# A change to a kernel

A Trainium2 kernel in raw Bass for eight cores. Each change is traced through the code before it is run; then its result is given, and at the end why.

## The inputs

From the reference program:

~~~python
kernel_name = 'mk_prb_d1_jaxref_1024_963ab6'
def setup_inputs(seed: int = 0):
    np.random.seed(seed)
    _w = jnp.asarray
    def _L0_attn_setup():
        import jax, jax.numpy as jnp
        import numpy as np
        D_MODEL = 1024
        N_HEADS = 16
        WINDOW = 128
        N_GLOBAL = 1
        DILATION = 1
        B, T = (2, 2048)
        def _combined_mask(T, window, dilation, n_global):
            rows = jnp.arange(T)[:, None]
            cols = jnp.arange(T)[None, :]
            diff = rows - cols
            local = (cols <= rows) & (diff <= window * dilation) & (diff % dilation == 0)
            g = min(n_global, T)
            glob = (rows < g) | (cols < g)
            return local | glob
        key = jax.random.key(seed)
        ks = jax.random.split(key, 9)
        s = 0.02
        return {'x': jax.random.normal(ks[0], (B, T, D_MODEL), jnp.float32), 'Wq': jax.random.normal(ks[1], (D_MODEL, D_MODEL), jnp.float32) * s, 'bq': jnp.zeros((D_MODEL,), jnp.float32), 'Wk': jax.random.normal(ks[2], (D_MODEL, D_MODEL), jnp.float32) * s, 'bk': jnp.zeros((D_MODEL,), jnp.float32), 'Wv': jax.random.normal(ks[3], (D_MODEL, D_MODEL), jnp.float32) * s, 'bv': jnp.zeros((D_MODEL,), jnp.float32), 'Wo': jax.random.normal(ks[4], (D_MODEL, D_MODEL), jnp.float32) * s, 'bo': jnp.zeros((D_MODEL,), jnp.float32)}
    _L0_attn_in = _L0_attn_setup()
    def _L0_ffn_setup():
        import jax, jax.numpy as jnp
        import numpy as np
        DIM = 1024
        EXPERT_DIM = 2048
        N_EXPERTS = 2
        B, T = (4, 2048)
        key = jax.random.key(seed)
        ks = jax.random.split(key, 10)
        s = 0.02
        return {'x': jax.random.normal(ks[0], (B, T, DIM), dtype=jnp.float32), 'W_router': jax.random.normal(ks[1], (DIM, N_EXPERTS), dtype=jnp.float32) * s, 'router_bias': jnp.zeros((N_EXPERTS,), dtype=jnp.float32), 'Wg': jax.random.normal(ks[2], (N_EXPERTS, DIM, EXPERT_DIM), dtype=jnp.float32) * s, 'Wu': jax.random.normal(ks[3], (N_EXPERTS, DIM, EXPERT_DIM), dtype=jnp.float32) * s, 'Wd': jax.random.normal(ks[4], (N_EXPERTS, EXPERT_DIM, DIM), dtype=jnp.float32) * s, 'Sg': jax.random.normal(ks[5], (DIM, EXPERT_DIM), dtype=jnp.float32) * s, 'Su': jax.random.normal(ks[6], (DIM, EXPERT_DIM), dtype=jnp.float32) * s, 'Sd': jax.random.normal(ks[7], (EXPERT_DIM, DIM), dtype=jnp.float32) * s}
    _L0_ffn_in = _L0_ffn_setup()
    _d = {
        "L0_attn_x": _L0_attn_in["x"],
        "L0_attn_Wq": _L0_attn_in["Wq"],
        "L0_attn_bq": _L0_attn_in["bq"],
        "L0_attn_Wk": _L0_attn_in["Wk"],
        "L0_attn_bk": _L0_attn_in["bk"],
        "L0_attn_Wv": _L0_attn_in["Wv"],
        "L0_attn_bv": _L0_attn_in["bv"],
        "L0_attn_Wo": _L0_attn_in["Wo"],
        "L0_attn_bo": _L0_attn_in["bo"],
        "L0_ffn_W_router": _L0_ffn_in["W_router"],
        "L0_ffn_router_bias": _L0_ffn_in["router_bias"],
        "L0_ffn_Wg": _L0_ffn_in["Wg"],
        "L0_ffn_Wu": _L0_ffn_in["Wu"],
        "L0_ffn_Wd": _L0_ffn_in["Wd"],
        "L0_ffn_Sg": _L0_ffn_in["Sg"],
        "L0_ffn_Su": _L0_ffn_in["Su"],
        "L0_ffn_Sd": _L0_ffn_in["Sd"],
    }
    _x0 = _d["L0_attn_x"]
    _d["L0_attn_x"] = jax.random.normal(jax.random.fold_in(jax.random.key(seed), 1), (8, 2048, 1024), dtype=_x0.dtype)
    del _x0
    return _d
~~~

## The kernel

This version passes the check below. Parts that the changes do not touch are left out, as marked.

~~~python
import numpy as np
import concourse.bass as bass
import concourse.mybir as mybir
from concourse.bass_utils import run_bass_kernel_spmd
F32 = mybir.dt.float32
BF16 = mybir.dt.bfloat16
I32 = mybir.dt.int32
AF = mybir.ActivationFunctionType
ALU = mybir.AluOpType
T = 2048
D = 1024
NH = 16
NP = NH // 2
F = 2048
NE = 2
EPS = 1e-5
# ... lines 17 to 22 stand in the diff
GSLOTS = 256
NS = T + 128
NTS = NS // 128
NJ = 2 * NTS
NZ, NY = 6, 4
LAST_N = 16 * NG - 1
GB = (5, 0, 1, 2)
UB = (6, 3, 4, 7)
DB = (5, 6, 0, 3)
TWO_ONES = 1.0 + 0x3F80 / 2.0 ** 23
class Signal:
    def __init__(self, nc, name, known):
        self.sem = nc.alloc_semaphore(name)
        self.name = name
# ... lines 37 to 39 left out
    def tick(self, *event, by=1):
        self.value += by
        self.now[event] = self.value
        return by
    def at(self, *event):
        if self.known is None:
            return 1
        return self.known[self.name][event]
# ... lines 48 to 82 left out
def emit(nc, known):
    signals = []
    def signal(name):
        signals.append(Signal(nc, name, known))
        return signals[-1]
    def dram(n, sh, dt=F32, kind="ExternalInput"):
        return nc.dram_tensor(n, sh, dt, kind=kind).ap()
    dx = dram("x", [T, D])
    dWqk = dram("Wqk", [NP, 128, 2048])
    dWv = dram("Wv", [2, 128, 4096])
    dWo = dram("Wo", [2, 128, 4096])
    dbv = dram("bv", [1, D])
    dbo = dram("bo", [1, D])
# ... lines 96 to 99 left out
    dcst = dram("cst", [128, 119])
    dtri = dram("tri", [128, 128])
    dmask = dram("mask", [128, 1024])
    dident = dram("ident", [128, 128])
    dout = dram("out", [T, D], F32, "ExternalOutput")
    dxn = dram("xns", [T, D], BF16, "Internal")
# ... lines 106 to 110 left out
    def part(t, lo, shape, dt=None):
        dt = dt or BF16
        n = int(np.prod(shape))
        size = 4 if dt == F32 else 2
        v = t[:, lo // 2:lo // 2 + n * size // 2]
        if dt == F32:
            v = v.bitcast(F32)
        if len(shape) == 2:
            v = v.rearrange("p (a b) -> p a b", a=shape[0])
        elif len(shape) == 3:
            v = v.rearrange("p (a b c) -> p a b c", a=shape[0], b=shape[1])
        return v
    xr = S("xr", [128, 16384], BF16)
    hTr = S("hT", [128, 32768], BF16)
    a0, a1 = S("a0", [128, 8192], BF16), S("a1", [128, 8192], BF16)
    e0, e1 = S("e0", [128, 4096], BF16), S("e1", [128, 4096], BF16)
    e2, e3 = S("e2", [128, 8192], BF16), S("e3", [128, 8192], BF16)
    gur = S("gur", [128, 8192], BF16)
    misc = S("misc", [128, 6144], BF16)
    xnT = part(xr, 0, [8, T])
# ... lines 131 to 138 stand in the diff
    Kp = [part(e2, 4096 * i, [T]) for i in range(2)]
    wqk = [part(e2, 8192 + 4096 * i, [2, 8, 128]) for i in range(2)]
    E0 = [part(e3, 4096 * i, [T]) for i in range(2)]
    V0 = part(e3, 8192, [NP, 2, 128])
    ust = [part(e0, 0, [T], F32), part(e2, 8192, [T], F32)]
    wo = [part(e0, 0, [8, 512]), part(e1, 0, [8, 512])]
# ... lines 145 to 150 stand in the diff
    mask = part(misc, 7168, [2, 512])
    bob = part(misc, 0, [D], F32)
    xst = [part(misc, 4096 + 2048 * i, [512], F32) for i in range(2)]
    sto = [part(misc, 8192 + 2048 * i, [512], F32) for i in range(2)]
    xs7 = part(xr, 0, [7, NS])
    xsl = part(gur, 0, [NS])
    nat = [part(gur, 4608 + 2048 * i, [D]) for i in range(2)]
    hr = [part(hTr, 2 * NS * f, [NS]) for f in range(15)] + [part(a0, 0, [NS])]
    raw = [e0, e2[:, 0:4096]]
    sel = [part(e2, 8192 + 4096 * i, [2048]) for i in range(2)] + [part(e1, 4096 * i, [2048]) for i in range(2)]
    draw = [[e3, a1], [e2, gur]]
    dsel = [[part(gur, 4608, [4096]), part(a0, 4608, [4096])]] + [
        [part(xr, 16384 * i, [4096]), part(xr, 16384 * i + 8192, [4096])] for i in range(2)]
    zrow = [part(misc, 2048 * i, [512], F32) for i in range(NZ)]
    yout = [part(e0, 2048 * i, [512], F32) for i in range(NY)]
    tri = part(e3, 12288, [128])
    onesb = part(e3, 12544, [128])
    padi = part(e3, 13120, [34], F32).bitcast(I32)
    pay = part(e3, 13264, [32], F32).bitcast(I32).rearrange("p (a b) -> p a b", a=16)
    slotf = part(e3, 13392, [2, 16], F32)
    sloti = part(e3, 13520, [16], F32).bitcast(I32)
    h0b = part(e3, 13584, [16])
# ... lines 173 to 180 left out
    ident = S("ident_s", [128, 128], BF16)
    P0 = part(misc, 11264, [16, 32])
    row0 = K0z
    cst = S("cst_s", [128, 119], F32)
    wrs = cst[:, 85:101].rearrange("p (t e) -> p t e", t=8)
    rbs, bqk = cst[:, 101:103], cst[:, 103:119]
    wrd = S("wrd", [128, 8], F32)
    wrHL = S("wrHL", [128, 8, 2], BF16)
    thr = S("thr", [128, 1], F32)
    stat = S("stat", [128, 4, 16], F32)
    dhl = S("dhl", [128, 16, 2], F32)
    rtr = S("rtr", [128, 6, 16], F32)
    kons = S("kons", [128, 1], F32)
    den0 = S("den0", [128, 16], F32)
# ... lines 195 to 208 stand in the diff
    pad_out, slot_out, slot_in = signal("pad_out"), signal("slot_out"), signal("slot_in")
    nat_in = [signal("nat_in0"), signal("nat_in1")]
    raw_in = [signal("raw_in0"), signal("raw_in1")]
    draw_in = [signal("draw_in0"), signal("draw_in1")]
# ... lines 213 to 218 stand in the diff
    fill_mm, fill_act, fill_vec = signal("fill_mm"), signal("fill_act"), signal("fill_vec")
    k0_vec = signal("k0_vec")
    sc_mm, exp_act = signal("sc_mm"), signal("exp_act")
    msk_vec, msk_pool = signal("msk_vec"), signal("msk_pool")
    pv_mm, den_act, nrm_vec = signal("pv_mm"), signal("den_act"), signal("nrm_vec")
    o0_mm, o0_vec = signal("o0_mm"), signal("o0_vec")
    g_mm, g_act = signal("g_mm"), signal("g_act")
    u_mm, u_vec = signal("u_mm"), signal("u_vec")
    d_mm, d_vec = signal("d_mm"), signal("d_vec")
    xb_pool = signal("xb_pool")
    slot_vec = signal("slot_vec")
    xs_mm, xs_act = signal("xs_mm"), signal("xs_act")
    sel_vec, sel_act = signal("sel_vec"), signal("sel_act")
    dsel_act, dsel_vec = signal("dsel_act"), signal("dsel_vec")
    rg_mm, ru_mm, rg_act, ru_vec = signal("rg_mm"), signal("ru_mm"), signal("rg_act"), signal("ru_vec")
    rd_mm, rd_vec = signal("rd_mm"), signal("rd_vec")
# ... lines 235 to 240 left out
    def xs(td, lo, hi):
        return xs7[:, td, lo:hi] if td < 7 else xsl[:, lo:hi]
# ... lines 243 to 247 left out
        return dh, t, dh * NG + t // 2
    def last_tile(d):
        dh, g = divmod(d, NG)
        return NTS * dh + min(2 * g + 1, NTS - 1)
    def down_copy(d):
        return dsel[0] if d == 0 else dsel[1 + d % 2]
    def down_copy_before(d):
        return None if d < 3 else last_tile(d - 2)
    def by_quarter(t):
        return t[:, :].rearrange("p (q c) -> p q c", q=2)
    def v_dst(nt, ih):
        return V[:, nt, 768 * ih:768 * ih + 768].rearrange("p (a b) -> p a b", a=4)
    def tensor_program(pe):
# ... lines 261 to 282 stand in the diff
            if nt == 0:
                pe.wait_ge(set_vec.sem, set_vec.at("wrL"))
            for td in range(8):
                mm = pe.matmul(pb[4][:, 2 * nt:2 * nt + 2], xnT[:, td, 128 * nt:128 * (nt + 1)], wrHL[:, td, :],
                               start=(td == 0), stop=(td == 7))
            mm.then_inc(ln_mm.sem, ln_mm.tick("rt", nt))
        def fill(key, i, last):
            bank = fill_bank(key)
            if i == 0:
                before = BEFORE[key]
                if before is not None:
                    if before[0] in "es":
                        pe.wait_ge(fill_act.sem, fill_act.at(*before))
                    else:
                        pe.wait_ge(fill_vec.sem, fill_vec.at(*before))
            if key[0] in "qk":
                kind, it, n = key
                if i == 0:
                    if kind == "q" and n == 0:
                        pe.wait_ge(wqk_in[it % 2].sem, 16 * (it // 2 + 1))
                    if it == 0:
                        pe.wait_ge(ln_act.sem, ln_act.at("xnT", 4 * n + 3))
                mm = pe.matmul(bank[:], wqk[it % 2][:, 0 if kind == "q" else 1, i, :], xnT[:, i, 512 * n:512 * (n + 1)],
                               start=(i == 0), stop=(i == 7))
# ... lines 307 to 313 stand in the diff
                f, n = key[1:]
                if i == 0 and n == 0:
                    pe.wait_ge(gu_in[f].sem, 16)
                mm = pe.matmul(bank[:], gu[f][:, 1, i, :], xnT[:, i, 512 * n:512 * (n + 1)],
                               start=(i == 0), stop=(i == 7))
            elif key[0] == "e":
                it, c = key[1:]
                lo = 256 if c == 0 else 0
                pe.wait_ge(k0_vec.sem, k0_vec.at("k", it))
                pe.wait_ge(fill_vec.sem, fill_vec.at("q", it, c))
                mm = pe.matmul(bank[:, lo:512], K0z[it % 2][:], Qp[it % 2][:, 512 * c + lo:512 * (c + 1)],
                               start=True, stop=True)
            elif key[0] == "s":
# ... lines 327 to 329 left out
                for kt in range(16):
                    mm = pe.matmul(bank[:, 2 * kt:2 * kt + 2], Kp[it % 2][:, 128 * kt:128 * (kt + 1)],
                                   Q0z[it % 2][:], start=True, stop=True)
            else:
                pe.wait_ge(slot_vec.sem, slot_vec.at("h0b"))
                pe.wait_ge(set_vec.sem, set_vec.at("ones"))
                pe.wait_ge(tri_in.sem, 16)
                pe.matmul(bank[:, 0:16], tri, h0b, start=True, stop=False, skip_group_check=True)
                for nt in range(NT):
                    mm = pe.matmul(bank[:, 1 + nt:17], onesb, h0b[:, nt:nt + 1].broadcast_to([128, 16 - nt]),
                                   start=False, stop=(nt == NT - 1), skip_group_check=True)
            if last:
                mm.then_inc(fill_mm.sem, fill_mm.tick(*key))
        def scores(G):
            it, s = divmod(G, 8)
            if G == 0:
                pe.wait_ge(v_vec.sem, v_vec.at(NT - 1))
# ... lines 347 to 354 left out
            for kt in (2 * s, 2 * s + 1):
                n = 256 if kt < 15 else 128
                for hh in range(2):
                    rows = slice(64 * hh, 64 * hh + 64)
                    mm = pe.matmul(pb[hh][:, 256 * (kt % 2):256 * (kt % 2) + n], Kp[it % 2][rows, 128 * kt:128 * (kt + 1)],
                                   Qp[it % 2][rows, 128 * kt:128 * kt + n], start=True, stop=True)
            mm.then_inc(sc_mm.sem, sc_mm.tick(G))
        def pv(G):
# ... lines 363 to 369 left out
            if G == 8 * 4:
                pe.wait_ge(fill_vec.sem, fill_vec.at("v", NT - 1))
# ... lines 372 to 378 left out
            for hh in range(2):
                mm = pe.matmul(chunk_bank(G)[:, 256 * hh + 128:256 * hh + 256], stationary(2 * s + 1, hh),
                               P[hh][:, 256:384], start=False, stop=(s == 0), skip_group_check=True)
            if s >= 1:
# ... lines 383 to 387 left out
                for hh in range(2):
                    mm = pe.matmul(chunk_bank(G)[:, 256 * hh:256 * hh + 256], V0[:, it, hh, :],
                                   E0[it % 2][:, 256 * s:256 * (s + 1)],
                                   start=False, stop=True, skip_group_check=True)
            mm.then_inc(pv_mm.sem, pv_mm.tick(G))
# ... lines 393 to 399 left out
        for nt in range(NT):
            if nt + 1 < NT:
# ... lines 402 to 416 left out
        def row0_out():
# ... lines 418 to 420 left out
            for half in range(2):
                for kt in range(16):
                    for j in range(4):
                        it = 4 * half + j
                        mm = pe.matmul(pb[7][32 * j:32 * j + 32, 192 * half:192 * half + 192], P0[:, kt, :],
                                       V[:, kt, 192 * it:192 * it + 192], start=(kt == 0), stop=(kt == 15))
            mm.then_inc(o0_mm.sem, o0_mm.tick("out"))
        def row0_transposes():
            pe.wait_ge(o0_vec.sem, o0_vec.at("row"))
            for half in range(2):
                lo = 768 + 128 * half
                mm = pe.transpose(pb[7].bitcast(BF16)[:, lo:lo + 128], row0[half][:], ident[:])
            mm.then_inc(o0_mm.sem, o0_mm.tick("T"))
        def gate(k):
# ... lines 435 to 445 left out
            for td in range(8):
                mm = pe.matmul(pb[GB[k % 4]][:], gu[f % 4][:, 0, td, :], xnT[:, td, 512 * n:512 * (n + 1)],
                               start=(td == 0), stop=(td == 7))
            mm.then_inc(g_mm.sem, g_mm.tick(k))
        def up(k):
# ... lines 451 to 455 left out
            for td in range(8):
                mm = pe.matmul(pb[UB[k % 4]][:], gu[f % 4][:, 1, td, :], xnT[:, td, 512 * n:512 * (n + 1)],
                               start=(td == 0), stop=(td == 7))
            mm.then_inc(u_mm.sem, u_mm.tick(k))
        def down(m):
# ... lines 461 to 479 left out
            for f in range(16):
                mm = pe.matmul(bank[:], hT[:, f, 128 * nt:128 * (nt + 1)], wd[dh][:, f, :],
                               start=False, stop=(f == 15))
            mm.then_inc(d_mm.sem, d_mm.tick(m))
        def gathered_transposes(t):
# ... lines 485 to 490 left out
            for td in range(8):
                mm = pe.transpose(tile[:, 128 * td:128 * (td + 1)], nat[t % 2][:, 128 * td:128 * (td + 1)], ident[:])
            mm.then_inc(xs_mm.sem, xs_mm.tick(t))
        def routed_up(n):
# ... lines 495 to 508 left out
            for td in range(8):
                mm = pe.matmul(pb[GB[n % 4]][:, 0:width], wts[:, 0, td, :], xs(td, cols.start, cols.stop),
                               start=(td == 0), stop=(td == 7))
            mm.then_inc(rg_mm.sem, rg_mm.tick(n))
# ... lines 513 to 518 left out
            for td in range(8):
                mm = pe.matmul(pb[UB[n % 4]][:, 0:width], wts[:, 1, td, :], xs(td, cols.start, cols.stop),
                               start=(td == 0), stop=(td == 7))
            mm.then_inc(ru_mm.sem, ru_mm.tick(n))
        def routed_down(j):
# ... lines 524 to 538 left out
            for f in range(16):
                w = down_copy(d)[f // 8][:, 512 * (f % 8):512 * (f % 8) + 512]
                mm = pe.matmul(bank[:], hr[f][:, 128 * t:128 * (t + 1)], w, start=(f == 0), stop=(f == 15))
            mm.then_inc(rd_mm.sem, rd_mm.tick(j))
# ... lines 543 to 554 left out
        for n in range(16 * NG):
            routed_up(n)
        for j in range(NJ):
            routed_down(j)
    def vector_program(v):
        v.memset(onesb, 1.0).then_inc(set_vec.sem, set_vec.tick("ones"))
        v.memset(kons[:], EPS).then_inc(set_vec.sem, set_vec.tick("kons"))
        def router_weights():
            v.wait_ge(cst_in.sem, 16)
            v.tensor_sub(thr[:], rbs[:, 1:2], rbs[:, 0:1]).then_inc(set_vec.sem, set_vec.tick("thr"))
            v.tensor_sub(wrd[:], wrs[:, :, 0], wrs[:, :, 1]).then_inc(set_vec.sem, set_vec.tick("wrd"))
            v.wait_ge(set_vec.sem, set_vec.at("wrd"))
            v.tensor_copy(wrHL[:, :, 0], wrd[:]).then_inc(set_vec.sem, set_vec.tick("wrH"))
            v.wait_ge(set_vec.sem, set_vec.at("wrH"))
# ... lines 569 to 579 stand in the diff
            st = stat[:, nt % 4, :]
            v.wait_ge(ln_vec.sem, ln_vec.at("var", nt))
            v.wait_ge(ln_act.sem, ln_act.at("rstd", nt))
            v.scalar_tensor_tensor(out=st[:, 15:16], in0=st[:, 12:13], scalar=-1.0, in1=st[:, 14:15],
                                   op0=ALU.mult, op1=ALU.mult).then_inc(ln_vec.sem, ln_vec.tick("shift", nt))
        def v_evac(nt, ih, bank):
            return v.tensor_tensor(v_dst(nt, ih).rearrange("p a (b c) -> p a b c", b=3)[:, :, 0:3:2, :],
                                   bank.rearrange("p (a b c) -> p a b c", a=4, b=2),
                                   bvb[:, 512 * ih:512 * (ih + 1)].rearrange("p (a b c) -> p a b c", a=4, b=2),
                                   ALU.add)
        def slots(key):
            v.wait_ge(fill_mm.sem, fill_mm.at(*key))
            v.wait_ge(slot_vec.sem, slot_vec.at("top"))
            v.tensor_add(slotf[:, 1, :], slotf[:, 0, :], fill_bank(key)[:, 0:16]).then_inc(slot_vec.sem, slot_vec.tick("f"))
# ... lines 594 to 597 left out
            v.tensor_scalar(out=cut[:, 0:8], in0=cst[:, 16:24], scalar1=n0, scalar2=256.0,
# ... lines 599 to 606 left out
            v.tensor_scalar(out=gsel[:, 0:8], in0=cst[:, 77:85], scalar1=l0, scalar2=2048.0,
# ... lines 608 to 622 left out
        def fill_evac(key):
# ... lines 624 to 639 left out
            elif key[0] == "k":
                it, n = key[1:]
                v.wait_ge(fill_mm.sem, fill_mm.at(*key))
                v.tensor_scalar(out=Kp[it % 2][:, 512 * n:512 * (n + 1)], in0=fill_bank(key)[:],
                                scalar1=bqk[:, 8 + it:9 + it], scalar2=None, op0=ALU.add).then_inc(
                    fill_vec.sem, fill_vec.tick(*key))
                if n == 0:
                    v.wait_ge(fill_vec.sem, fill_vec.at(*key))
                    if it < 2:
                        v.wait_ge(set_pool.sem, set_pool.at("K0z"))
                    for hh in range(2):
                        rows = slice(64 * hh, 64 * hh + 64)
                        k0_op = v.tensor_copy(K0z[it % 2][rows, hh:hh + 1], Kp[it % 2][rows, 0:1])
# ... lines 653 to 658 stand in the diff
                v.wait_ge(fill_mm.sem, fill_mm.at(*key))
                v.tensor_copy(ust[f][:, 512 * n:512 * (n + 1)], fill_bank(key)[:]).then_inc(
                    fill_vec.sem, fill_vec.tick(*key))
            elif key[0] == "r":
                slots(key)
# ... lines 664 to 688 stand in the diff
            rt_vec.sem, rt_vec.tick("dhl"))
        v.wait_ge(rt_vec.sem, rt_vec.at("dhl"))
        v.tensor_add(rtr[:, 0, :], dhl[:, :, 0], dhl[:, :, 1]).then_inc(rt_vec.sem, rt_vec.tick("delta"))
        def router():
            v.wait_ge(rt_vec.sem, rt_vec.at("delta"))
            v.tensor_scalar(out=rtr[:, 3, :], in0=rtr[:, 0, :], scalar1=thr[:, 0:1], scalar2=None,
                            op0=ALU.is_ge).then_inc(rt_vec.sem, rt_vec.tick("h0"))
            v.wait_ge(rt_act.sem, rt_act.at("e"))
            v.tensor_scalar_add(rtr[:, 1, :], rtr[:, 1, :], 1.0).then_inc(rt_vec.sem, rt_vec.tick("e1"))
            v.wait_ge(rt_vec.sem, rt_vec.at("e1"))
            v.reciprocal(rtr[:, 2, :], rtr[:, 1, :]).then_inc(rt_vec.sem, rt_vec.tick("s0"))
            v.wait_ge(rt_vec.sem, rt_vec.at("s0"))
            for e in range(NE):
# ... lines 702 to 720 left out
            v.tensor_copy(pay[:, :, 0], cst[:, 25:41]).then_inc(slot_vec.sem, slot_vec.tick("pay"))
            v.tensor_mul(slotf[:, 0, :], rtr[:, 3, :], cst[:, 0:16]).then_inc(slot_vec.sem, slot_vec.tick("top"))
# ... lines 723 to 726 left out
            for dh in range(2):
                v.tensor_scalar(out=row2[:, dh, :], in0=tok[:], scalar1=2.0, scalar2=float(dh),
                                op0=ALU.mult, op1=ALU.add).then_inc(slot_vec.sem, slot_vec.tick("row2", dh))
        def mask_mul(i):
            n = 512 if i % 16 < 14 else 384
            v.wait_ge(exp_act.sem, exp_act.at(i))
            if i == 0:
                v.wait_ge(mask_in.sem, 16)
            P = pt[i % NPT]
            v.tensor_mul(P[:, 0:n], P[:, 0:n], mask[:, 0 if i % 16 == 0 else 1, 0:n]).then_inc(
                msk_vec.sem, msk_vec.tick(i))
        def normalize(c):
            it, cc = divmod(c, 8)
# ... lines 740 to 745 stand in the diff
        for G in range(NDS):
            mask_mul(2 * G)
            for half in range(2):
                for key, i, last in STEPS[G][half]:
                    if last:
                        fill_evac(key)
            if G >= 1:
                normalize(G - 1)
            if G == 10:
                router()
            if G == 45:
                slot_rows()
        normalize(NDS - 1)
        def row0_out():
# ... lines 760 to 762 left out
            for half in range(2):
                heads = pb[7][:, 192 * half:192 * half + 192].rearrange("p (a b) -> p a b", a=3)[:, 0:3:2, :]
                row = v.tensor_scalar(out=row0[half].rearrange("p (a b) -> p a b", a=2), in0=heads,
                                      scalar1=den0[:, half:half + 1], scalar2=None, op0=ALU.mult)
            row.then_inc(o0_vec.sem, o0_vec.tick("row"))
        def row0_columns():
            v.wait_ge(o0_mm.sem, o0_mm.at("T"))
            for half in range(2):
                for hh in range(2):
                    rows = slice(64 * hh, 64 * hh + 64)
                    lo = 768 + 136 * half + hh
                    column = v.tensor_copy(aTh[half][rows, :, 0], pb[7].bitcast(BF16)[rows, lo:lo + 103:34])
# ... lines 775 to 850 left out
            if j == last_tile(d) and 1 <= d and d + 2 < 2 * NG and (d + 2) % NG < NG - 1:
                down_select(d + 2)
            y_evac(j)
    def scalar_program(s):
        def rstd(nt):
            st = stat[:, nt % 4, :]
            s.wait_ge(ln_vec.sem, ln_vec.at("var", nt))
            if nt == 0:
                s.wait_ge(set_vec.sem, set_vec.at("kons"))
            s.activation(st[:, 14:15], st[:, 13:14], AF.Ln, bias=kons[:, 0:1], scale=1.0).then_inc(
                ln_act.sem, ln_act.tick("ln", nt))
            s.wait_ge(ln_act.sem, ln_act.at("ln", nt))
            s.activation(st[:, 14:15], st[:, 14:15], AF.Exp, scale=-0.5).then_inc(ln_act.sem, ln_act.tick("rstd", nt))
# ... lines 864 to 873 stand in the diff
            s.copy(xnT[:, :, 128 * nt:128 * (nt + 1)], pbT[nt % 2].rearrange("p (t c) -> p t c", t=8)).then_inc(
                ln_act.sem, ln_act.tick("xnT", nt))
        def fill_evac(key):
            if key[0] == "e":
                it, c = key[1:]
                lo = 256 if c == 0 else 0
                s.wait_ge(fill_mm.sem, fill_mm.at(*key))
                if it < 2 and c == 0:
                    s.wait_ge(set_pool.sem, set_pool.at("E0", it))
                s.activation(E0[it % 2][0:2, 512 * c + lo:512 * (c + 1)], fill_bank(key)[0:2, lo:512],
                             AF.Exp, scale=0.125).then_inc(fill_act.sem, fill_act.tick(*key))
            elif key[0] == "s":
                it = key[1]
                s.wait_ge(fill_mm.sem, fill_mm.at(*key))
                if it == 0:
# ... lines 889 to 909 stand in the diff
            if c >= 2:
                s.wait_ge(nrm_vec.sem, nrm_vec.at(c - 2))
            s.activation(lnd[c % 2][0:64, :], bank[64:128, 0:256], AF.Ln)
            s.activation(lnd[c % 2][64:128, :], bank[0:64, 256:512], AF.Ln).then_inc(den_act.sem, den_act.tick("ln", c))
            s.wait_ge(den_act.sem, den_act.at("ln", c))
            s.activation(rec[c % 2], lnd[c % 2][:], AF.Exp, scale=-1.0).then_inc(den_act.sem, den_act.tick("rec", c))
        def exp(i):
            n = 512 if i % 16 < 14 else 384
            s.wait_ge(sc_mm.sem, sc_mm.at(i // 2))
            s.activation(pt[i % NPT][:, 0:n], pb[i % 2][:, 0:n], AF.Exp, scale=0.125).then_inc(
                exp_act.sem, exp_act.tick(i))
        for G in range(NDS):
            exp(2 * G)
# ... lines 923 to 931 left out
            if G == 9:
                s.wait_ge(rt_vec.sem, rt_vec.at("delta"))
                s.activation(rtr[:, 1, :], rtr[:, 0, :], AF.Exp, scale=-1.0).then_inc(rt_act.sem, rt_act.tick("e"))
# ... lines 935 to 964 left out
            f, cols = rn(n)
            s.wait_ge(rg_mm.sem, rg_mm.at(n))
            s.activation(hr[f][:, cols], pb[GB[n % 4]][:, 0:cols.stop - cols.start], AF.Silu).then_inc(
                rg_act.sem, rg_act.tick(n))
            if n % NG == NG - 4:
                select(n + 3)
            if n == LAST_N - 8:
                down_select(0)
        for d in range(1, 2 * NG):
            down_select(d)
    def gpsimd_program(g):
        def load_wqk(it):
            if it >= 2:
# ... lines 978 to 987 stand in the diff
            v_set = g.memset(vones[:, nt, 1:3 * NP:3, :], TWO_ONES)
            if nt == 0:
                for i in range(2):
                    g.memset(Q0z[i][:], 0.0)
                g.memset(P0.rearrange("p a b -> p (a b)"), 1.0).then_inc(set_pool.sem, set_pool.tick("P0"))
                g.memset(K0z[0][:], 0.0)
                g.memset(K0z[1][:], 0.0).then_inc(set_pool.sem, set_pool.tick("K0z"))
            if nt == 9:
                load_wqk(1)
# ... lines 997 to 1007 stand in the diff
        g.memset(V0.rearrange("p a b c -> p (a b c)"), 0.0).then_inc(set_pool.sem, set_pool.tick("V0"))
        def mask_mul(i):
            n = 512 if i % 16 < 14 else 384
            g.wait_ge(exp_act.sem, exp_act.at(i))
            P = pt[i % NPT]
            g.tensor_mul(P[:, 0:n], P[:, 0:n], mask[:, 0 if i % 16 == 1 else 1, 0:n]).then_inc(
                msk_pool.sem, msk_pool.tick(i))
        def load_gu(f):
            if f >= 6:
                g.wait_ge(u_mm.sem, u_mm.at(4 * (f - 4) + 3))
            elif f >= 4:
                g.wait_ge(g_mm.sem, g_mm.at(4 * (f - 4) + 3))
            g.dma_start(out=gu[f % 4].rearrange("p a t d -> p (a t d)"), in_=dGUs[f]).then_inc(gu_in[f % 4].sem, 16)
# ... lines 1021 to 1026 left out
        def gather(t):
# ... lines 1028 to 1031 left out
            g.indirect_dma_start(nat[t % 2], None, dxn, bass.IndirectOffsetOnAxis(ap=tok[:, t:t + 1], axis=0),
# ... lines 1033 to 1040 left out
        def load_draw(dh, piece):
            half, q = divmod(piece, 4)
# ... lines 1043 to 1048 left out
            g.dma_start(out=draw[dh][half][:, 2048 * q:2048 * q + 2048],
                        in_=dDr[dh, half, :, 2048 * q:2048 * q + 2048]).then_inc(draw_in[dh].sem, 16)
        def fetch_z(j):
            dh, t, d = rj(j)
            if j >= NZ:
                g.wait_ge(rd_vec.sem, rd_vec.at(j - NZ))
            g.indirect_dma_start(zrow[j % NZ], None, dz, bass.IndirectOffsetOnAxis(ap=row2[:, dh, t:t + 1], axis=0),
                                 bounds_check=last_row, oob_is_err=False).then_inc(zrow_in[j % NZ].sem, 16)
        def store_y(j):
            dh, t, d = rj(j)
            g.wait_ge(rd_vec.sem, rd_vec.at(j))
            g.indirect_dma_start(out_rows, bass.IndirectOffsetOnAxis(ap=row2[:, dh, t:t + 1], axis=0), yout[j % NY],
                                 None, bounds_check=last_row, oob_is_err=False).then_inc(y_out[j % NY].sem, 16)
        g.wait_ge(mask_in.sem, 16)
        for i in range(NST):
            if i % 16 == 2 and i < 16 * 6:
                load_wqk(i // 16 + 2)
# ... lines 1066 to 1071 stand in the diff
                mask_mul(i)
            if i == 44:
                g.wait_ge(slot_vec.sem, slot_vec.at("i"))
                g.wait_ge(slot_vec.sem, slot_vec.at("pay"))
                g.wait_ge(pad_out.sem, 16)
            if 44 <= i < 76 and i % 2 == 0:
                place((i - 44) // 2)
        g.wait_ge(u_vec.sem, u_vec.at(7))
        g.wait_ge(pv_mm.sem, pv_mm.at(8 * NP - 1))
        for dh in range(2):
            g.dma_start(out=wo[dh].rearrange("p t d -> p (t d)"), in_=dWo[dh]).then_inc(wo_in.sem, 16)
        for f in range(4, 16):
            load_gu(f)
            if f == 6:
# ... lines 1086 to 1089 left out
        for i in range(4):
            g.wait_ge(xn_out[i].sem, 64)
        for m in range(32):
            if m == 0:
                g.wait_ge(bo_in.sem, 16)
# ... lines 1095 to 1109 left out
            fetch_z(j)
        for f in range(4, 16):
            load_raw(f)
            if f < 12:
                load_draw(0, f - 4)
        for piece in range(4):
            load_draw(1, piece)
        for j in range(NJ):
            store_y(j)
            if j + NZ < NJ:
                fetch_z(j + NZ)
            if j == last_tile(0):
                for piece in range(4, 8):
                    load_draw(1, piece)
# ... lines 1124 to 1139 stand in the diff
        row = V[0:1, 0, :].rearrange("p (a b) -> p a b", a=NP)
        def key0_rows(ih):
            for hh in range(2):
                sy.dma_start(out=V0[hh:hh + 1, 4 * ih:4 * ih + 4, hh, :],
                             in_=row[:, 4 * ih:4 * ih + 4, 64 * hh:64 * hh + 128]).then_inc(v0_in[ih].sem, 16)
        sy.wait_ge(v_vec.sem, v_vec.at(0))
        key0_rows(0)
        sy.wait_ge(fill_vec.sem, fill_vec.at("v", 0))
        key0_rows(1)
        sy.wait_ge(slot_out.sem, 256)
        sy.dma_start(out=slt[:], in_=dslot.rearrange("(s p) c -> p s c", p=128)).then_inc(slot_in.sem, 16)
        sy.wait_ge(nrm_vec.sem, nrm_vec.at(8 * NP - 1))
        sy.dma_start(out=bob, in_=dbo.broadcast_to([128, D])).then_inc(bo_in.sem, 16)
        def load_x(m):
            dh, nt = divmod(m, 16)
            if m >= 2:
                sy.wait_ge(d_vec.sem, d_vec.at(m - 2))
            sy.dma_start(out=xst[m % 2], in_=dx[128 * nt:128 * (nt + 1), 512 * dh:512 * (dh + 1)]).then_inc(
# ... lines 1158 to 1160 left out
        for m in range(32):
            dh, nt = divmod(m, 16)
            sy.wait_ge(d_vec.sem, d_vec.at(m))
            sy.dma_start(out=dz.rearrange("(t a) d -> t a d", a=2)[128 * nt:128 * (nt + 1), dh, :],
# ... lines 1165 to 1179 left out
def kernel(L0_attn_x, L0_attn_Wq, L0_attn_bq, L0_attn_Wk, L0_attn_bk, L0_attn_Wv,
# ... lines 1181 to 1200 left out
    t = 128 * np.arange(NT)[None, :] + p
    pad = np.tile(np.array([[2.0 * T, 0.0]], np.float32), (128, NTS))
    groups = GSLOTS * np.arange(9)[None, :]
    cst = np.zeros((128, 119), np.float32)
    cst[:, 0:16], cst[:, 16:24], cst[:, 25:41], cst[:, 41:75] = T - 1 - t, groups[:, 1:] - 127, t, pad
    cst[:, 77:85] = groups[:, :8]
    cst[:, 85:101] = rows(L0_ffn_W_router).transpose(1, 0, 2).reshape(128, 16)
    cst[:, 101:103] = arr(L0_ffn_router_bias, (1, NE))
    cst[:, 103:111], cst[:, 111:119] = arr(L0_attn_bq).reshape(8, 128).T, arr(L0_attn_bk).reshape(8, 128).T
    com = {
        "Wqk": arr(np.stack([by_pair(L0_attn_Wq), by_pair(L0_attn_Wk)], axis=2), (NP, 128, 2048)),
        "Wv": by_half(arr(L0_attn_Wv).T), "Wo": by_half(arr(L0_attn_Wo).T),
        "bv": arr(L0_attn_bv, (1, D)), "bo": arr(L0_attn_bo, (1, D)),
# ... lines 1214 to 1216 left out
        "cst": cst, "tri": (p < np.arange(128)[None, :]).astype(np.float32),
        "mask": _masks(), "ident": np.eye(128, dtype=np.float32),
# ... lines 1219 to 1223 left out
~~~

## The check

Each version is built for the chip and then run in the instruction-level simulator with its race detector on. The run must end, and the outputs must be finite and agree with the reference within bounds. A version can fail by a data race, a semaphore race, a deadlock, NaN or inf, wrong values, a read of memory that it has not written, or a refusal by the build. The simulator fills memory that was never written with NaN and refuses most reads of bytes that still belong to an earlier tile.

## Change 1, to the kernel above

~~~diff
--- before.py
+++ after.py
@@ -17,6 +17,7 @@
 NT = T // 128
 VR = 192 * NP
 NPT = 4
+NX = 5
 NST = 16 * NP
 NDS = 8 * NP
 NG = 9
@@ -131,8 +132,10 @@
     aTh = [part(a0, 0, [4, T]), part(a1, 0, [4, T])]
     wv = [part(a1, 8192 * ih, [8, 512]) for ih in range(2)]
     hT = part(hTr, 0, [16, T])
-    stx = [part(hTr, 4096 * i, [D], F32) for i in range(3)] + [part(e3, 0, [D], F32)]
-    xnb = [part(hTr, 12288 + 2048 * i, [D]) for i in range(2)] + [part(e3, 4096 + 2048 * i, [D]) for i in range(2)]
+    stx = [part(hTr, 4096 * i, [D], F32) for i in range(3)] + [part(e3, 4096 * i, [D], F32) for i in range(2)]
+    xnb = [part(a0, 2048 * i, [D]) for i in range(8)] + [part(gur, 4096 + 2048 * i, [D]) for i in range(6)] + [
+        part(hTr, 12288 + 2048 * i, [D]) for i in range(2)]
+    wvf = [part(a1, 8192 + 4096 * i, [1024], F32) for i in range(2)] + [part(e1, 4096 * i, [1024], F32) for i in range(2)]
     V = part(hTr, 16384, [NT, VR])
     vones = part(hTr, 16384, [NT * VR // 2], F32).rearrange("p (k a b) -> p k a b", k=NT, a=3 * NP)
     Qp = [part(e0, 0, [T]), part(e1, 0, [T])]
@@ -145,6 +148,7 @@
     wd = [part(e2, 0, [16, 512]), part(e3, 0, [16, 512])]
     gu = [part(gur, 4096 * i, [2, 8, 128]) for i in range(4)]
     bvb = part(gur, 0, [D], F32)
+    identf = part(misc, 9216, [128], F32)
     pt = [part(misc, 1024 * i, [512]) for i in range(NPT)]
     rec = [part(misc, 5120 + 1024 * i, [256], F32) for i in range(2)]
     lnd = [part(misc, 9216 + 1024 * i, [256], F32) for i in range(2)]
@@ -195,14 +199,14 @@
     pb = [nc.alloc_psum_tensor(f"pb{i}", [128, 512], F32).ap() for i in range(8)]
     pbT = [pb[3].bitcast(BF16), pb[7].bitcast(BF16)]
     ident_in, mask_in = signal("ident_in"), signal("mask_in")
-    x_in = [signal(f"x_in{i}") for i in range(4)]
-    wv_in = [signal(f"wv_in{i}") for i in range(3)]
+    x_in = [signal(f"x_in{i}") for i in range(NX)]
+    wvf_in, wv_in = [signal(f"wvf_in{i}") for i in range(4)], signal("wv_in")
     wqk_in = [signal(f"wqk_in{i}") for i in range(2)]
     v0_in = [signal("v0_in0"), signal("v0_in1")]
     gu_in = [signal(f"gu_in{i}") for i in range(4)]
     wo_in = signal("wo_in")
     wd_in = [signal(f"wd_in{i}") for i in range(2)]
-    bv_in, bo_in = signal("bv_in"), signal("bo_in")
+    bv_in, bo_in = [signal("bv_in0"), signal("bv_in1")], signal("bo_in")
     xr_in = [signal("xr_in0"), signal("xr_in1")]
     z_out = [signal("z_out0"), signal("z_out1")]
     cst_in, tri_in, xn_out = signal("cst_in"), signal("tri_in"), [signal(f"xn_out{i}") for i in range(4)]
@@ -213,6 +217,7 @@
     zrow_in = [signal(f"zrow_in{i}") for i in range(NZ)]
     y_out = [signal(f"y_out{i}") for i in range(NY)]
     set_pool, set_vec = signal("set_pool"), signal("set_vec")
+    wv_pool = signal("wv_pool")
     ln_vec, ln_act, ln_mm = signal("ln_vec"), signal("ln_act"), signal("ln_mm")
     v_mm, v_vec = signal("v_mm"), signal("v_vec")
     rt_vec, rt_act = signal("rt_vec"), signal("rt_act")
@@ -261,22 +266,20 @@
         def transposes(nt):
             pe.wait_ge(ln_act.sem, ln_act.at("xn", nt))
             if nt == 0:
-                pe.wait_ge(ident_in.sem, 16)
+                pe.wait_ge(set_vec.sem, set_vec.at("ident"))
             if nt >= 2:
                 pe.wait_ge(ln_act.sem, ln_act.at("xnT", nt - 2))
             for td in range(8):
-                mm = pe.transpose(pbT[nt % 2][:, 128 * td:128 * (td + 1)], xnb[nt % 4][:, 128 * td:128 * (td + 1)],
+                mm = pe.transpose(pbT[nt % 2][:, 128 * td:128 * (td + 1)], xnb[nt][:, 128 * td:128 * (td + 1)],
                                   ident[:])
             mm.then_inc(ln_mm.sem, ln_mm.tick("xnT", nt))
         def first_v(nt):
             pe.wait_ge(ln_act.sem, ln_act.at("xnT", nt))
-            if nt == 0:
-                pe.wait_ge(wv_in[0].sem, 16)
             if nt >= 3:
                 pe.wait_ge(v_vec.sem, v_vec.at(nt - 3))
             for td in range(8):
-                if nt == 0 and td == 4:
-                    pe.wait_ge(wv_in[2].sem, 16)
+                if nt == 0 and td % 2 == 0:
+                    pe.wait_ge(wv_pool.sem, wv_pool.at(td // 2))
                 mm = pe.matmul(pb[nt % 3][:], xnT[:, td, 128 * nt:128 * (nt + 1)], wv[0][:, td, :],
                                start=(td == 0), stop=(td == 7))
             mm.then_inc(v_mm.sem, v_mm.tick(nt))
@@ -307,7 +310,7 @@
             elif key[0] == "v":
                 nt = key[1]
                 if nt == 0 and i == 0:
-                    pe.wait_ge(wv_in[1].sem, 16)
+                    pe.wait_ge(wv_in.sem, 16)
                 mm = pe.matmul(bank[:], xnT[:, i, 128 * nt:128 * (nt + 1)], wv[1][:, i, :],
                                start=(i == 0), stop=(i == 7))
             elif key[0] == "u":
@@ -569,11 +572,11 @@
             v.tensor_sub(wrHL[:, :, 1], wrd[:], wrHL[:, :, 0]).then_inc(set_vec.sem, set_vec.tick("wrL"))
         def stats(nt):
             st = stat[:, nt % 4, :]
-            v.wait_ge(x_in[nt % 4].sem, 16 * (nt // 4 + 1))
+            v.wait_ge(x_in[nt % NX].sem, 16 * (nt // NX + 1))
             if nt >= 4:
                 v.wait_ge(ln_act.sem, ln_act.at("xn", nt - 4))
-            v.bn_stats(st[:, 0:6], stx[nt % 4][:, 0:512])
-            v.bn_stats(st[:, 6:12], stx[nt % 4][:, 512:1024]).then_inc(ln_vec.sem, ln_vec.tick("bn", nt))
+            v.bn_stats(st[:, 0:6], stx[nt % NX][:, 0:512])
+            v.bn_stats(st[:, 6:12], stx[nt % NX][:, 512:1024]).then_inc(ln_vec.sem, ln_vec.tick("bn", nt))
             v.wait_ge(ln_vec.sem, ln_vec.at("bn", nt))
             v.bn_aggr(st[:, 12:14], st[:, 0:12]).then_inc(ln_vec.sem, ln_vec.tick("var", nt))
         def shift(nt):
@@ -653,6 +656,8 @@
                     k0_op.then_inc(k0_vec.sem, k0_vec.tick("k", it))
             elif key[0] == "v":
                 v.wait_ge(fill_mm.sem, fill_mm.at(*key))
+                if key[1] == 0:
+                    v.wait_ge(bv_in[1].sem, 16)
                 v_evac(key[1], 1, fill_bank(key)).then_inc(fill_vec.sem, fill_vec.tick(*key))
             elif key[0] == "u":
                 f, n = key[1:]
@@ -664,25 +669,31 @@
         def first_v_evac(nt):
             v.wait_ge(v_mm.sem, v_mm.at(nt))
             if nt == 0:
-                v.wait_ge(bv_in.sem, 16)
+                v.wait_ge(bv_in[0].sem, 16)
             v_evac(nt, 0, pb[nt % 3]).then_inc(v_vec.sem, v_vec.tick(nt))
+        def first_qk_evac(nt):
             if nt % 4 == 3:
                 fill_evac(("q", 0, nt // 4))
                 fill_evac(("k", 0, nt // 4))
+        router_weights()
+        v.wait_ge(ident_in.sem, 16)
+        v.tensor_copy(ident[:], identf).then_inc(set_vec.sem, set_vec.tick("ident"))
         stats(0)
         shift(0)
         stats(1)
         shift(1)
-        router_weights()
         stats(2)
         for nt in range(NT):
-            if nt + 3 < NT:
-                stats(nt + 3)
             if nt + 2 < NT:
                 shift(nt + 2)
             if nt >= 1:
                 first_v_evac(nt - 1)
+            if nt + 3 < NT:
+                stats(nt + 3)
+            if nt >= 1:
+                first_qk_evac(nt - 1)
         first_v_evac(NT - 1)
+        first_qk_evac(NT - 1)
         v.tensor_copy(padi, cst[:, 41:75]).then_inc(set_vec.sem, set_vec.tick("padi"))
         v.wait_ge(ln_mm.sem, ln_mm.at("rt", NT - 1))
         v.tensor_copy(dhl[:], pb[4][:, 0:32].rearrange("p (a b) -> p a b", a=16)).then_inc(
@@ -740,6 +751,9 @@
             bank = chunk_bank(c)
             R = rec[c % 2]
             v.wait_ge(den_act.sem, den_act.at("rec", c))
+            if c == 0:
+                v.wait_ge(xn_out[0].sem, 64)
+                v.wait_ge(xn_out[1].sem, 64)
             v.tensor_mul(aTh[it // 4][0:64, it % 4, 256 * cc:256 * (cc + 1)], bank[0:64, 0:256], R[0:64, :])
             v.tensor_mul(aTh[it // 4][64:128, it % 4, 256 * cc:256 * (cc + 1)], bank[64:128, 256:512], R[64:128, :]).then_inc(
                 nrm_vec.sem, nrm_vec.tick(c))
@@ -864,10 +878,7 @@
         def apply(nt):
             st = stat[:, nt % 4, :]
             s.wait_ge(ln_vec.sem, ln_vec.at("shift", nt))
-            if nt >= 4:
-                s.wait_ge(ln_mm.sem, ln_mm.at("xnT", nt - 4))
-                s.wait_ge(xn_out[nt % 4].sem, 16 * (nt // 4))
-            s.activation(xnb[nt % 4], stx[nt % 4], AF.Identity, bias=st[:, 15:16], scale=st[:, 14:15]).then_inc(
+            s.activation(xnb[nt], stx[nt % NX], AF.Identity, bias=st[:, 15:16], scale=st[:, 14:15]).then_inc(
                 ln_act.sem, ln_act.tick("xn", nt))
         def xnt_evac(nt):
             s.wait_ge(ln_mm.sem, ln_mm.at("xnT", nt))
@@ -889,21 +900,22 @@
                     s.wait_ge(set_pool.sem, set_pool.at("P0"))
                 s.activation(P0[:, :, 2 * it:2 * it + 2], fill_bank(key)[:, 0:32].rearrange("p (a b) -> p a b", a=16),
                              AF.Exp, scale=0.125).then_inc(fill_act.sem, fill_act.tick(*key))
-        s.dma_start(out=cst[:], in_=dcst).then_inc(cst_in.sem, 16)
         s.wait_ge(set_vec.sem, set_vec.at("kons"))
         s.activation(lnd[0][:, 0:1], kons[:, 0:1], AF.Ln)
         rstd(0)
         apply(0)
-        s.dma_start(out=bvb, in_=dbv.broadcast_to([128, D])).then_inc(bv_in.sem, 16)
+        s.dma_start(out=bvb[:, 0:512], in_=dbv[:, 0:512].broadcast_to([128, 512])).then_inc(bv_in[0].sem, 16)
         rstd(1)
         apply(1)
         rstd(2)
         for nt in range(NT):
             xnt_evac(nt)
+            if nt + 2 < NT:
+                apply(nt + 2)
             if nt + 3 < NT:
                 rstd(nt + 3)
-            if nt + 2 < NT:
-                apply(nt + 2)
+            if nt == 12:
+                s.dma_start(out=bvb[:, 512:1024], in_=dbv[:, 512:1024].broadcast_to([128, 512])).then_inc(bv_in[1].sem, 16)
         def den_rec(c):
             bank = chunk_bank(c)
             s.wait_ge(pv_mm.sem, pv_mm.at(c))
@@ -978,10 +990,10 @@
                 g.wait_ge(fill_mm.sem, fill_mm.at("k", it - 2, 3))
             g.dma_start(out=wqk[it % 2].rearrange("p a t d -> p (a t d)"), in_=dWqk[it]).then_inc(
                 wqk_in[it % 2].sem, 16)
-        g.dma_start(out=ident[:], in_=dident).then_inc(ident_in.sem, 16)
-        for half in range(2):
-            g.dma_start(out=wv[0].rearrange("p t d -> p (t d)")[:, 2048 * half:2048 * half + 2048],
-                        in_=dWv[0, :, 2048 * half:2048 * half + 2048]).then_inc(wv_in[2 * half].sem, 16)
+        for i in range(4):
+            g.wait_ge(wvf_in[i].sem, 16)
+            g.tensor_copy(wv[0][:, 2 * i:2 * i + 2, :], wvf[i].rearrange("p (t d) -> p t d", t=2)).then_inc(
+                wv_pool.sem, wv_pool.tick(i))
         load_wqk(0)
         for nt in range(NT):
             g.wait_ge(ln_act.sem, ln_act.at("xn", nt))
@@ -997,11 +1009,10 @@
             if nt == 11:
                 g.dma_start(out=mask.rearrange("p a b -> p (a b)"), in_=dmask).then_inc(mask_in.sem, 16)
             if nt == 13:
-                g.dma_start(out=wv[1].rearrange("p t d -> p (t d)"), in_=dWv[1]).then_inc(wv_in[1].sem, 16)
+                g.wait_ge(wv_pool.sem, wv_pool.at(3))
+                g.dma_start(out=wv[1].rearrange("p t d -> p (t d)"), in_=dWv[1]).then_inc(wv_in.sem, 16)
         v_set.then_inc(set_pool.sem, set_pool.tick("V"))
-        g.wait_ge(ln_mm.sem, ln_mm.at("xnT", NT - 1))
-        for i in range(4):
-            g.wait_ge(xn_out[i].sem, 64)
+        g.wait_ge(ln_act.sem, ln_act.at("xn", NT - 1))
         for i in range(2):
             g.memset(E0[i], 0.0).then_inc(set_pool.sem, set_pool.tick("E0", i))
         g.dma_start(out=tri, in_=dtri).then_inc(tri_in.sem, 16)
@@ -1066,6 +1077,8 @@
             if i % 16 == 4 and i >= 16 * 5 and i < 16 * 7:
                 if i // 16 == 5:
                     g.wait_ge(fill_vec.sem, fill_vec.at("v", NT - 1))
+                    g.wait_ge(xn_out[2].sem, 64)
+                    g.wait_ge(xn_out[3].sem, 64)
                 load_gu(2 * (i // 16 - 5))
                 load_gu(2 * (i // 16 - 5) + 1)
             if on_pool(i):
@@ -1124,16 +1137,21 @@
         for i in range(NY):
             g.wait_ge(y_out[i].sem, 16 * len(range(i, NJ, NY)))
     def sync_program(sy):
-        sy.dma_start(out=stx[0], in_=dx[0:128, :]).then_inc(x_in[0].sem, 16)
-        def keep_xn(nt):
+        def load_tile(nt):
+            if nt >= NX:
+                sy.wait_ge(ln_act.sem, ln_act.at("xn", nt - NX))
+            sy.dma_start(out=stx[nt % NX], in_=dx[128 * nt:128 * (nt + 1), :]).then_inc(x_in[nt % NX].sem, 16)
+        sy.dma_start(out=cst[:], in_=dcst).then_inc(cst_in.sem, 16)
+        sy.dma_start(out=identf, in_=dident).then_inc(ident_in.sem, 16)
+        load_tile(0)
+        load_tile(1)
+        for i in range(4):
+            sy.dma_start(out=wvf[i], in_=dWv[0, :, 1024 * i:1024 * i + 1024]).then_inc(wvf_in[i].sem, 16)
+        for nt in range(2, NT):
+            load_tile(nt)
+        for nt in range(NT):
             sy.wait_ge(ln_act.sem, ln_act.at("xn", nt))
-            sy.dma_start(out=dxn[128 * nt:128 * (nt + 1), :], in_=xnb[nt % 4]).then_inc(xn_out[nt % 4].sem, 16)
-        for nt in range(1, NT):
-            if nt >= 4:
-                keep_xn(nt - 4)
-            sy.dma_start(out=stx[nt % 4], in_=dx[128 * nt:128 * (nt + 1), :]).then_inc(x_in[nt % 4].sem, 16)
-        for nt in range(NT - 4, NT):
-            keep_xn(nt)
+            sy.dma_start(out=dxn[128 * nt:128 * (nt + 1), :], in_=xnb[nt]).then_inc(xn_out[nt // 4].sem, 16)
         sy.wait_ge(set_vec.sem, set_vec.at("padi"))
         sy.dma_start(out=dslot.rearrange("(p s) c -> p (s c)", p=128), in_=padi).then_inc(pad_out.sem, 16)
         sy.wait_ge(set_pool.sem, set_pool.at("V0"))
~~~

### Trace

**Step 1. The hunks in order.**
- `NX = 5`: a new ring length.
- Buffers: `stx` becomes five slots (three in `hTr`, two in `e3`), `xnb` becomes sixteen (`a0`, `gur`, `hTr`), and `wvf` is new in `a1` and `e1`.
- `identf`: new, 128 F32 at byte 9216 of `misc`.
- Signals: `x_in` has five, `wvf_in` four, `wv_in` one, `bv_in` two; `wv_pool` is new.
- PE: transposes wait on `"ident"` and read `xnb[nt]`; `first_v` waits `wv_pool`; the v fill waits `wv_in`.
- Vector: `stats` is modulo NX; there is a second `bv_in` wait, a reordered loop with `first_qk_evac`, an `identf` copy, and `xn_out` waits in `normalize(0)`.
- Scalar: `apply` loses its two waits, the `cst` DMA goes away, `bvb` loads in halves, and apply precedes rstd.
- Pool: copies `wvf` into `wv[0]`, drops the ident and `wv[0]` DMAs, shortens the wait before `E0`, and adds `xn_out` waits before `load_gu`.
- Sync: a new load order, with all stores of `xnb` after the loads.

**Step 2. Do the `stx` slots collide with anything?**
Three slots take `hTr` 0..12288, and two take `e3` 0..8192. `V0` starts at `e3` 8192 and `xnb[14]` at `hTr` 12288, so the slots are disjoint from both. `E0` covers `e3` 0..8192, but its memset follows `g.wait_ge(ln_act.sem, ln_act.at("xn", NT - 1))`. ScalarE has finished every apply by then, and each apply follows the statistics of its tile. Reuse: tile 5 goes to slot 0 and waits `xn` 0; tile 15 waits `xn` 10. `stats(5)` waits `x_in[0]` at 32, `stats(14)` waits `x_in[4]` at 48, and `stats(15)` waits `x_in[0]` at 64. Each matches its loads, and one load per slot is in flight.

**Step 3. Are the sixteen `xnb` slots free to be overwritten later?**
Tiles 0..7 fill `a0` 0..16384, tiles 8..13 fill `gur` 4096..16384, and tiles 14 and 15 fill `hTr` 12288..16384, just below `V`. No slot is written twice, so the waits removed from `apply` had nothing left to guard. `aTh[0]` is `a0`, and its first printed writer is `normalize(0)`, which now waits `xn_out[0]` and `xn_out[1]` at 64: tiles 0..7 under `xn_out[nt // 4]`. Only the full count of 64 is waited on, so shared increments by four DMAs are harmless. `load_gu(0)` waits `xn_out[2]` and `xn_out[3]`, tiles 8..15. Writes of `hT` at 12288 need a gate product, which needs `gu_in`, which follows those waits.

**Step 4. The `wvf` path.**
`wvf[0..1]` lie in `a1` 8192..16384, which is `wv[1]`; `wvf[2..3]` lie in `e1` 0..8192. The pool copies two row blocks per piece: `[128, 2, 512]` from 1024 F32, SBUF to SBUF, with equal shapes. `first_v(0)` waits `wv_pool.at(td // 2)` at td 0, 2, 4, 6, so piece i covers rows 2i and 2i+1. The `wv[1]` DMA at nt 13 waits `wv_pool.at(3)`, so the copies have read `wvf[0..1]`. `Qp[1]` at `e1` 0 is written by the q fill of pair 1, whose matmuls come on PE after `first_v(0)` had waited piece 3; its evacuation waits `fill_mm`. Whatever the unprinted lines place in `e1` above 4096 cannot be read here.

**Step 5. `identf` in `misc`. Who else touches bytes 9216..9728?**
`part(misc, 9216, [128], F32)` spans 9216..9728. `mask` is 7168..9216 and ends exactly there; `rec` ends at 7168; `P0` starts at 11264. But `lnd = [part(misc, 9216 + 1024 * i, [256], F32) for i in range(2)]` puts `lnd[0]` at 9216..10240. The whole of `identf` lies inside `lnd[0]`.

The late use in `den_rec` is far off: PE transposes have waited `"ident"` long before any `pv_mm`. Is there an early use? The scalar program opens with:

`s.wait_ge(set_vec.sem, set_vec.at("kons"))`
`s.activation(lnd[0][:, 0:1], kons[:, 0:1], AF.Ln)`

It writes bytes 9216..9220 on all 128 partitions, which is column 0 of `identf`.

**Step 6. Does anything order that write against the identity?**
The writer of `identf` is `sy.dma_start(out=identf, in_=dident).then_inc(ident_in.sem, 16)`, second on the sync queue, with no wait in front of it. Its reader is `v.tensor_copy(ident[:], identf)` behind `ident_in` at 16. The scalar activation waits only for `kons`, the second tick of `set_vec`, given by a memset before `router_weights()`. It waits neither `ident_in` nor `"ident"`.

In the other direction, the sync DMA waits for nothing from ScalarE, and the vector copy waits only `cst_in`, its own ticks and `ident_in`. The first `ln_act` tick comes with `rstd(0)`, after the activation, and nothing on the identity's path waits for it. So the ScalarE write is unordered both with the DMA's write and with the VectorE read of the same bytes. The Trainium skill says engines run their own streams in parallel and synchronise only through semaphores, so program text gives no order here.

In the old code the identity went by DMA straight into `ident`, a tensor of its own, and this warm-up write met no live data.

By timing the activation probably runs before the DMA lands, since a DMA has about 2 µs of fixed cost and this one queues behind `cst`. The final values would then often be right. The other order would put ln(EPS), about -11.5, into column 0 of the identity. The detector judges order, not luck.

**Step 7. Remaining places, briefly.**
Could the new loops deadlock? Vector trip 0 does `shift(2)`, which needs `rstd(2)`, issued before the scalar loop; then `stats(3)`. Trip 1 does `shift(3)`, which needs `rstd(3)` of scalar trip 0; that needs var 3, already done. Then `first_v_evac(0)` needs `v_mm(0)`, and `stats(4)` waits `xn` 0. In the last trips `shift` stops at nt 13 and `stats` at nt 12, as `apply` and `rstd` do. No cycle shows.

`stat` slots: `stats(nt + 3)` waits `xn` nt-1, which is four tiles back, so reuse is guarded.

`bvb`'s second half is loaded after `xnt_evac(12)` and read by `("v", 0)` behind `bv_in[1]` at 16. The halves are disjoint from `xnb` at `gur` 4096.

`cst` still signals `cst_in` by 16, now from the sync queue. `ident` is written once by VectorE before PE reads it.

**Step 8. Weighing.**
The reuse of `a0`, `gur`, `e3` and `a1` closes by named waits. The fault is `identf` sharing its first column with the scalar warm-up write to `lnd[0][:, 0:1]`, with no wait either way. It is unordered on every schedule and met in the first instructions, ahead of any wrong value it could cause. The forecast is a data race on `misc` bytes 9216..9220 between the ScalarE activation and the identity's DMA or its copy.

Verdict before the run: it fails with a data race (chance of passing: 4 in 100).

### Result

The version failed with a data race.

~~~text
RaceCondition: Single-core race (core 0)
WRITE(misc) without proper synchronization with prior op WRITE(misc) which is Activation instruction #1, but this WRITE is only synchronized with Activation instructions through #0. The current op is SDMA packets on HWDGE queue of SP (qSPDynamicHW) engines 0,1,2,3,4,5,6,7,8,9,10,11,12,13,14,15 (#1 on engine 0).
Prior Instruction I-10353 : ACT Activation out=[dt.float32@misc_set+2304:[[3072, 128], [1, 1]]] in=[dt.float32@kons_set:[[1, 128], [1, 1]], 0, 1, 0] func=ActivationFunctionType.Ln 
Current Instruction I-12422 :  SP DMACopy out=[dt.float32@misc_set+2304:[[3072, 128], [1, 128]]] in=[dt.float32@ident_set:[[128, 128], [1, 128]]] queue=qSPDynamicHW mode=Copy oob_is_err=True cce_op=AluOpType.bypass single_packet=False ant_dge_precooked=True  update:S[ident_in]+=16
~~~

## Trying a fix

Step 5 and step 6 found this fault: ACT's warm-up `AF.Ln` writes `misc_set+2304` (byte 9216, `lnd[0][:, 0:1]`), and the SP DMA of `dident` writes `identf` from the same byte. A repair must separate the two; `lnd[1]`, bytes 10240..11264, is clear of `identf`.

~~~diff
--- before.py
+++ after.py
@@ -902,5 +902,5 @@
                              AF.Exp, scale=0.125).then_inc(fill_act.sem, fill_act.tick(*key))
         s.wait_ge(set_vec.sem, set_vec.at("kons"))
-        s.activation(lnd[0][:, 0:1], kons[:, 0:1], AF.Ln)
+        s.activation(lnd[1][:, 0:1], kons[:, 0:1], AF.Ln)
         rstd(0)
         apply(0)
~~~

The warm-up now writes bytes 10240..10244, past the end of `identf` at 9728 and before `P0` at 11264. Its result is never read, and `den_rec(1)` later overwrites it from the same engine. The real write of `lnd[0]` follows `pv_mm`, hence PE's wait on `"ident"`. The remaining risk is a second fault hidden behind this early one, likely in unprinted placements in `e1` or `misc`; the traced waits make that unlikely. Chance of passing: 87 in 100.

The patched version passed the check.

The pass confirms that, in the simulator, the warm-up no longer meets the identity; the patched version was not run on a chip. The patch cures the fault by separating the bytes, adds no wait and gives up nothing of the change, since the warm-up still runs first. The doubt about placements in left-out lines was a guess, and the run showed no second fault.

## Why change 1 failed

Bytes lent to a staging buffer need an order against each writer on another engine, even one whose result nobody reads. The Trainium skill's overview says engines run in parallel unless semaphores join them.

The result on a chip could be wrong if the activation landed between the DMA and `v.tensor_copy(ident[:], identf)`: column 0 would hold ln(1e-5) (not run). An activation landing before the DMA, or after the copy has read `identf`, does no harm.

The trace in hindsight. Step 6 decided it: the sync DMA "waits for nothing from ScalarE", and the activation waits only for `kons`. Step 5 had already found the shared bytes.

Step 3's remark on writes of `hT` and step 4's remark that the evacuation of `Qp[1]` "waits `fill_mm`" rest on left-out lines. Step 6's "probably runs before the DMA lands" is a guess about timing; the message lists the activation as the prior write but shows no chip. The patched version, with only the warm-up's output moved, passed the check, which settles, for the simulator, the questions of steps 2, 3, 4 and 7 about `stx`, `xnb`, `wvf` and the loop order.

To carry over. When a change stages data in a reused byte range, list every writer of those bytes, including early warm-up instructions on other engines, and find the wait, or chain of waits, that orders each before the new load or after its last reader.
